# A change to a kernel

A Trainium2 kernel in raw Bass. Each change is traced through the code before it is run; then its result is given, and at the end why.

## The inputs

From the reference program:

~~~python
kernel_name = 'mk_decoder_postln_d2_seqx_r8_daa6f8'
~~~

The reference program's inputs, by name, type and shape:

~~~text
x: float32 [64, 64, 128]
ctx_1024: float32 [64, 64, 128]
mask_BxS2_bk0: bool [64, 64]
L0_attn_Wq: float32 [128, 128]
L0_attn_bq: float32 [128]
L0_attn_Wk: float32 [128, 128]
L0_attn_bk: float32 [128]
L0_attn_Wv: float32 [128, 128]
L0_attn_bv: float32 [128]
L0_attn_Wo: float32 [128, 128]
L0_attn_bo: float32 [128]
L0_attn_rel_bias: float32 [16, 257]
L0_xattn_Wq: float32 [128, 128]
L0_xattn_Wk: float32 [128, 128]
L0_xattn_Wv: float32 [128, 128]
L0_xattn_Wo: float32 [128, 128]
L0_ffn_Ws1: float32 [128, 64]
L0_ffn_Ws2: float32 [64, 128]
L0_ffn_W1: float32 [8, 128, 64]
L0_ffn_W2: float32 [8, 64, 128]
L0_ffn_Wr: float32 [128, 8]
L1_attn_proj_mat: float32 [8, 128]
L1_attn_Wq: float32 [128, 128]
L1_attn_bq: float32 [128]
L1_attn_Wk: float32 [128, 128]
L1_attn_bk: float32 [128]
L1_attn_Wv: float32 [128, 128]
L1_attn_bv: float32 [128]
L1_attn_Wo: float32 [128, 128]
L1_attn_bo: float32 [128]
L1_xattn_g1: float32 [128]
L1_xattn_b1: float32 [128]
L1_xattn_g2: float32 [128]
L1_xattn_b2: float32 [128]
L1_xattn_Wq: float32 [128, 1024]
L1_xattn_Wkv: float32 [128, 2048]
L1_xattn_Wout: float32 [1024, 128]
L1_ffn_norm1_w: float32 [128]
L1_ffn_w1: float32 [512, 128]
L1_ffn_act_scale: float32 [1]
L1_ffn_act_bias: float32 [1]
L1_ffn_norm2_w: float32 [512]
L1_ffn_w2: float32 [128, 512]
~~~

## The kernel

This version passes the check below. Parts that the changes do not touch are left out, as marked.

~~~python
from contextlib import ExitStack
import numpy as np
import concourse.bass as bass
from concourse import mybir
F32 = mybir.dt.float32
BF16 = mybir.dt.bfloat16
I32 = mybir.dt.int32
ALU = mybir.AluOpType
ACT = mybir.ActivationFunctionType
AX = mybir.AxisListType
P = 128
S = 64
B = 64
H = 16
DH = 8
NT = B * S // P
T = 4
G = NT // T
GB = 2 * T
PAIRS = H // 2
VW = 2 * DH + 2
# ... lines 22 to 31 left out
def columns(widths):
    at, where = 0, {}
    for name, width in widths.items():
        where[name] = (at, at + width)
        at += width
    return where, at
class Count:
    def __init__(self, i, per):
        self.i, self.per = i, per
    def __call__(self, n):
        assert 1 <= n <= self.per
        return self.i * self.per + n
class Chain:
    def __init__(self, eng, sem, i, per):
        self.eng, self.sem, self.at, self.n = eng, sem, Count(i, per), 0
    def __call__(self, ins):
        self.n += 1
        ins.then_inc(self.sem, 1)
        self.eng.wait_ge(self.sem, self.at(self.n))
class Norm:
    def __init__(self, sb):
        self.sums, self.stats, self.moments = sb("sums", [P, T, P]), sb("stats", [P, T, 6]), sb("mom", [P, T, 2])
def residual_group(nc, c, norm, step, i, branch, x):
    step(nc.vector.tensor_tensor(norm.sums[:, :, :], branch, x, ALU.add))
    for t in range(T):
        last = nc.vector.bn_stats(norm.stats[:, t, :], norm.sums[:, t, :])
    step(last)
    nc.vector.tensor_scalar(c["stream"][:, bass.ds(i * T, T), :], norm.sums[:, :, :], 1.0, None, ALU.mult)
    for t in range(T):
        last = nc.vector.bn_aggr(norm.moments[:, t, :], norm.stats[:, t, :])
    step(last)
    return keep_moments(nc, c, norm, i)
def keep_moments(nc, c, norm, i):
    return nc.vector.tensor_scalar(c["moments"][:, bass.ds(i * T, T), :], norm.moments[:, :, :], 1.0, None, ALU.mult)
# ... lines 66 to 402 stand in the diff
        last = nc.vector.tensor_scalar(xs[:, t, :], c["stream"][:, bass.ds(tile, 1), :], c["moments"][:, bass.ds(tile, 1), 0],
                                       c["rstd"][:, bass.ds(tile, 1)], ALU.subtract, ALU.mult)
    return last
def experts_phase(nc, ctx, c, name):
    sb = lambda n, shape, dt=F32: ctx.enter_context(nc.sbuf_tensor(f"{name}_{n}", shape, dt))
    s = {n: c["sem"](f"{name}_{n}") for n in (
        "staged xT_ps xT_sb logits_ps pad_zero gap expgap prob up pick relu_done gated hidden down_ps down_sb y_ps "
        "steps router_steps").split()}
    w, ps = c["w"], c["psum"]
    E, F = 8, 64
    C = E * F // P
    xs, xT, norm = sb("xs", [P, T, P]), sb("xT", [P, T * P]), Norm(sb)
    logits, best, gap = sb("logits", [P, T, E]), sb("best", [P, T, E]), sb("gap", [P, T])
    chosen, prob = sb("chosen", [P, T, E]), sb("prob", [P, T, E, F], BF16)
    relu, gated, hid = sb("relu", [P, 2, T * P]), sb("gated", [P, 2, T * P]), sb("hid", [P, C + 1, T * P])
    yT = sb("yT", [P, T * P])
    with nc.Block() as block:
        @block.tensor
        def _(pe):
            def columns_of(g):
                pe.wait_ge(s["staged"], Count(g, 1)(1))
                for t in range(T):
                    last = nc.tensor.transpose(ps[:, 0, t * P:(t + 1) * P], xs[:, t, :], c["const"]("ident"))
                last.then_inc(s["xT_ps"], 1)
            def route(g):
                pe.wait_ge(s["xT_sb"], Count(g, 1)(1))
                for t in range(T):
                    last = nc.tensor.matmul(ps[:, 1, t * E:(t + 1) * E], xT[:, t * P:(t + 1) * P], w("e_wr"), start=True, stop=True)
                last.then_inc(s["logits_ps"], 1)
            def raise_(g, n):
                if n >= 2:
                    pe.wait_ge(s["relu_done"], Count(g, C + 1)(n - 1))
                rows = P if n < C else F
                nc.tensor.matmul(ps[0:rows, 2 + n % 2, :], w("e_w1")[:, n * P:n * P + rows], xT[:, :],
                                 start=True, stop=True).then_inc(s["up"], 1)
            def pick(g, n):
                if n == 0:
                    pe.wait_ge(s["prob"], Count(g, 1)(1))
# ... lines 441 to 454 left out
            def main(g, ahead):
# ... lines 456 to 471 left out
                    last = nc.tensor.transpose(ps[:, 7, t * P:(t + 1) * P], yT[:, t * P:(t + 1) * P], c["const"]("ident"))
# ... lines 473 to 481 left out
        def _(act):
            def columns_of(g):
                act.wait_ge(s["xT_ps"], Count(g, 1)(1))
                nc.scalar.copy(xT[:, :], ps[:, 0, :]).then_inc(s["xT_sb"], 1)
            def exponent(g):
                act.wait_ge(s["gap"], Count(g, 1)(1))
                nc.scalar.activation(gap[:, :], gap[:, :], ACT.Exp).then_inc(s["expgap"], 1)
            def relu_of(g, n):
                rows = P if n < C else F
# ... lines 491 to 493 left out
                nc.scalar.activation(relu[0:rows, n % 2, :], ps[0:rows, 2 + n % 2, :], ACT.Relu).then_inc(s["relu_done"], 1)
# ... lines 495 to 501 left out
            def main(g, ahead):
# ... lines 503 to 512 left out
                nc.scalar.copy(yT[:, :], ps[:, 6, :]).then_inc(s["down_sb"], 1)
# ... lines 514 to 522 left out
        def _(dve):
            nc.vector.memset(hid[:, C, :], 0.0).then_inc(s["pad_zero"], 1)
            def stage(g):
                stage_tiles(nc, c, xs, g).then_inc(s["staged"], 1)
                dve.wait_ge(s["staged"], Count(g, 1)(1))
                nc.vector.tensor_scalar(c["stream"][:, bass.ds(g * T, T), :], xs[:, :, :], 1.0, None, ALU.mult)
            def route(g):
                step = Chain(dve, s["router_steps"], g, 5)
# ... lines 531 to 535 left out
                nc.vector.tensor_tensor(gap[:, :], best[:, :, 1], best[:, :, 0], ALU.subtract).then_inc(s["gap"], 1)
# ... lines 537 to 541 left out
                nc.vector.tensor_tensor(prob[:, :, :, :], chosen[:, :, :].unsqueeze(3).to_broadcast([P, T, E, F]),
                                        gap[:, :].unsqueeze(2).unsqueeze(3).to_broadcast([P, T, E, F]), ALU.mult).then_inc(s["prob"], 1)
            def main(g, ahead):
# ... lines 545 to 562 left out
def fourier_phase(nc, ctx, c, name):
    sb = lambda n, shape, dt=F32: ctx.enter_context(nc.sbuf_tensor(f"{name}_{n}", shape, dt))
    s = {n: c["sem"](f"{name}_{n}") for n in (
        "consts lifted staged based xT_ps xT_sb k_ps k_sb v_ps v_sb q_ps q_sb z_ps reduced rounded wrapped feats kv_ps kv_sb kvT_ps kvT_sb o_ps o_sb "
        "y_ps yT_sb yt_ps steps out_read").split()}
    w, ps = c["w"], c["psum"]
    ident = c["const"]("ident")
# ... lines 570 to 579 left out
    xs, xT = sb("xs", [P, T, P]), sb("xT", [P, T * P])
    stats = sb("stats", [P, T, 6])
# ... lines 582 to 602 left out
    with nc.Block() as block:
        @block.tensor
        def _(pe):
            def columns_of(g):
                pe.wait_ge(s["staged"], g + 1)
                if g >= 1:
                    pe.wait_ge(s["kvT_sb"], 2 * g)
                for t in range(T):
                    last = nc.tensor.transpose(ps[:, 6, t * P:(t + 1) * P], xs[:, t, :], ident)
                last.then_inc(s["xT_ps"], 1)
            def keys_and_values(g):
                pe.wait_ge(s["xT_sb"], g + 1)
                nc.tensor.matmul(ps[:, 7, :], w("f_wk"), xT[:, :], start=True, stop=True).then_inc(s["k_ps"], 1)
                for t in range(T):
                    last = nc.tensor.matmul(ps[:, 6, t * P:(t + 1) * P], xT[:, t * P:(t + 1) * P], w("f_wv"), start=True, stop=True)
                last.then_inc(s["v_ps"], 1)
            def queries(g):
                pe.wait_ge(s["k_sb"], g + 1)
                nc.tensor.matmul(ps[:, 7, :], w("f_wq"), xT[:, :], start=True, stop=True).then_inc(s["q_ps"], 1)
            def angles(N):
# ... lines 623 to 629 left out
                for q in range(2):
                    out = ps[:, 2 * (N % 2) + q, :]
                    rows = slice(S * q, S * q + S)
# ... lines 633 to 639 left out
            def key_values(N):
                g, n = divmod(N, UPG)
                t, u = divmod(n, KU)
                if n == 0:
                    pe.wait_ge(s["v_sb"], g + 1)
# ... lines 645 to 683 left out
            def combine(g):
# ... lines 685 to 687 left out
                for batch in range(4):
                    for q in range(Q4):
                        at = (batch * Q4 + q) * P
# ... lines 691 to 735 left out
        def _(act):
# ... lines 737 to 740 left out
            def columns_of(g):
                act.wait_ge(s["xT_ps"], g + 1)
                nc.scalar.copy(xT[:, :], ps[:, 6, :]).then_inc(s["xT_sb"], 1)
# ... lines 744 to 807 left out
        def _(dve):
# ... lines 809 to 811 left out
            def keys(g):
                dve.wait_ge(s["k_ps"], g + 1)
                nc.vector.tensor_scalar(kT[:, :], ps[:, 7, :], turn_scale, kb[:, :], ALU.mult, ALU.add).then_inc(s["k_sb"], 1)
            def values(g):
                dve.wait_ge(s["v_ps"], g + 1)
                for n in range(4):
                    odd, b = divmod(n, 2)
                    half = slice(b * S, (b + 1) * S)
# ... lines 820 to 846 left out
            def residual(g):
# ... lines 848 to 850 left out
                nc.vector.tensor_tensor(x, ps[:, 7, :].rearrange("p (t d) -> p t d", d=P), x, ALU.add).then_inc(s["out_read"], 1)
# ... lines 852 to 883 left out
                    last = nc.gpsimd.tensor_scalar(xs[:, t, :], c["stream"][:, tile, :], c["moments"][:, tile, 0:1],
                                                   c["rstd"][:, tile:tile + 1], ALU.subtract, ALU.mult)
                last.then_inc(s["staged"], 1)
                pool.wait_ge(s["staged"], g + 1)
                nc.gpsimd.tensor_tensor(c["stream"][:, g * T:(g + 1) * T, :], xs[:, :, :],
                                        w("f_bo").unsqueeze(1).to_broadcast([P, T, P]), ALU.add).then_inc(s["based"], 1)
def latents_bitlinear_phase(nc, ctx, c, name, out):
    sb = lambda n, shape, dt=F32: ctx.enter_context(nc.sbuf_tensor(f"{name}_{n}", shape, dt))
    s = {n: c["sem"](f"{name}_{n}") for n in (
        "mats_in mask_in ab_ps ab_sb stats2 root2 prep mags mag_ps wsteps quant "
        "ctx_in0 ctx_in1 scaled prep0 prep1 prep2 staged latT_ps XT_sb XT16 X_ps X_sb th_ps th_sb rough top scores exped sums sums_read recip share00 share01 share10 share11 "
        "px_ps px_sb y_ps yT_sb yt_ps out_read var1 root1 x_ready x_ps xiT_sb deq1 h_ps r_sb squared hh ss2 root2b hn q_ready q_ps hiT_sb "
        "d_ps d_read var3 root3 normed stored0 stored1 steps asteps").split()}
    w, ps = c["w"], c["psum"]
    stream, moments, rstd, momc = c["stream"], c["moments"], c["rstd"], c["ctx_moments"]
    ident, ident16 = c["const"]("ident"), c["ident16"]
    out = out.rearrange("(n k) s d -> (k s) n d", k=2)
    QB = 4
    Q = B // QB
    TQ = 2
# ... lines 904 to 908 left out
    keep, drop, bias = sb("keep", [P, NT]), sb("drop", [P, NT]), sb("bias", [P, B])
# ... lines 910 to 913 left out
    with ExitStack() as early:
# ... lines 915 to 918 left out
        with nc.Block() as block:
# ... lines 920 to 924 left out
            def _(pe):
# ... lines 926 to 928 left out
                for h in range(H):
                    if h == 8:
                        pe.wait_ge(s["ab_sb"], 4)
                    par = h % 2
                    r = slice(par * S, par * S + S)
                    at = (h % 8 // 2) * P
# ... lines 935 to 939 left out
            def _(act):
                for q in range(2):
                    act.wait_ge(s["ab_ps"], q + 1)
                    for par in range(2):
                        heads = slice(8 * q + par, 8 * q + 8, 2)
                        nc.scalar.activation(A[:, heads, :], ps[:, par, :].rearrange("p (h d) -> p h d", d=P), ACT.Copy,
                                             scale=0.125).then_inc(s["ab_sb"], 1)
# ... lines 947 to 987 left out
    X = sb("X", [P, 2, QB, P])
    th, th16 = sb("th", [P, 2, QB, H, S]), sb("th16", [P, 2, QB, H, S], BF16)
    top = sb("top", [P, 4, PAIRS], BF16)
    prob = sb("prob", [P, 4, 2, 512])
    recip, turned, small = sb("recip", [P, 2, 512]), sb("turned", [P, 512]), sb("small", [P, 16])
# ... lines 993 to 995 left out
    stats, mom1, mom3 = sb("stats", [P, TQ, 6]), sb("mom1", [P, TQ, 2]), sb("mom3", [P, TQ, 2])
# ... lines 997 to 1053 left out
            def scores(b):
                q, k = divmod(b, QB)
                if b >= 1:
                    pe.wait_ge(s["exped"], b)
                pe.wait_ge(s["th_sb"], QB * (q + 1))
                for n in range(2):
                    nc.tensor.matmul(ps[:, SC + n, :], XT[:, q % 3, k, :, :], th[:, q % 2, k, 8 * n:8 * n + 8, :], start=True, stop=False)
# ... lines 1061 to 1196 left out
            def exponent(b):
                act.wait_ge(s["scores"], b + 1)
                if b >= 4:
                    act.wait_ge(s["px_ps"], b - 3)
                    act.wait_ge(s["sums"], b // 2 - 1)
                nc.scalar.activation(prob[:, b % 4, :, :], ps[:, SC:SC + 2, :], ACT.Exp, bias=bias[:, b:b + 1]).then_inc(s["exped"], 1)
# ... lines 1203 to 1236 left out
            def measure(q):
                act.wait_ge(s["hh"], q + 1)
                for t in range(TQ):
                    last = nc.scalar.activation(r[:, t, :], hh[:, t, :], ACT.Square, accum_out=ss2[:, t:t + 1])
                last.then_inc(s["ss2"], 1)
# ... lines 1242 to 1280 left out
            def step(ins):
                count[0] += 1
                ins.then_inc(s["steps"], 1)
                dve.wait_ge(s["steps"], count[0])
# ... lines 1285 to 1314 left out
            def divide(b):
                q, k = divmod(b, QB)
                dve.wait_ge(s["px_ps"], b + 1)
                dve.wait_ge(s[f"share{b % 2}{b // 2 % 2}"], 128 * (b // 4 + 1))
                if k == 0 and q >= 2:
                    dve.wait_ge(s["y_ps"], q - 1)
                nc.vector.tensor_tensor(px[:, q % 2, :, k, :], ps[:, GA:GA + 2, :].rearrange("p a (h s) -> p (a h) s", s=S),
                                        share[:, (b // 2) % 2, b % 2, :, :].rearrange("p a (h s) -> p (a h) s", s=S),
                                        ALU.mult).then_inc(s["px_sb"], 1)
            def residual(q):
                x = stream[:, TQ * q:TQ * q + TQ, :]
                dve.wait_ge(s["yt_ps"], q + 1)
                nc.vector.tensor_tensor(x, ps[:, SC, 0:256].rearrange("p (t d) -> p t d", d=P), x, ALU.add).then_inc(s["out_read"], 1)
# ... lines 1328 to 1453 left out
                nc.gpsimd.tensor_tensor(cx[:, :, :], gx[:, 0, :, :], gx[:, 1, :, :], ALU.add).then_inc(s["staged"], 1)
# ... lines 1455 to 1466 left out
    var_ready = c["sem"](f"{name}_var_ready")
    root_ready = c["sem"](f"{name}_root_ready")
    rstd = c["rstd"]
# ... lines 1470 to 1476 left out
            nc.vector.tensor_scalar(rstd[:, :], c["moments"][:, :, 1], LN_EPS, None, ALU.add).then_inc(var_ready, 1)
# ... lines 1478 to 1483 left out
def build(nc, ins, out):
# ... lines 1485 to 1488 left out
    with ExitStack() as ctx:
        sb = lambda n, shape, dt=F32: ctx.enter_context(nc.sbuf_tensor(n, shape, dt))
        late, const = sb("late_weights", [P, n_w - n_early]), sb("const", [P, n_c])
# ... lines 1492 to 1494 left out
        taken = []
        def semaphore(n):
            taken.append(nc.alloc_semaphore(name=n))
# ... lines 1498 to 1502 left out
        c = {
            "sem": semaphore,
            "w": weight, "const": lambda n: const[:, slice(*where_c[n])],
            "stream": sb("stream", [P, NT, P]), "moments": sb("moments", [P, NT, 2]), "rstd": sb("rstd", [P, NT]),
            "ctx_moments": sb("ctx_moments", [P, NT, 2]),
            "bq_scaled": sb("bq_scaled", [P, 1]), "ident16": sb("ident16", [P, P], BF16),
            "psum": ctx.enter_context(nc.psum_tensor("psum", [P, 8, 512], F32)),
# ... lines 1510 to 1515 left out
        c["relbias"] = early_room.enter_context(nc.sbuf_tensor("relbias", [P, H, S], F32))
# ... lines 1517 to 1549 left out
    rows = lambda v: np.broadcast_to(np.reshape(v, (1, -1)), (P, np.size(v)))
    turned = lambda wt: wt.reshape(H, 2, DH // 2, P)[:, ::-1].reshape(P, P).T
# ... lines 1552 to 1564 left out
    wo = np.zeros((4, 4, 4, 4, DH, P), np.float32)
# ... lines 1566 to 1597 left out
def kernel(**inputs):
# ... lines 1599 to 1602 left out
    ins = {n: nc.dram_tensor(f"in_{n}", a.shape, mybir.dt.from_np(a.dtype), kind="ExternalInput").ap() for n, a in arrays.items()}
# ... lines 1604 to 1606 left out
~~~

## The check

Each version is built for the chip and then run in the instruction-level simulator with its race detector on. The run must end, and the outputs must be finite and agree with the reference within bounds. A version can fail by a data race, a semaphore race, a deadlock, NaN or inf, wrong values, a read of memory that it has not written, or a refusal by the build. The simulator fills memory that was never written with NaN and refuses most reads of bytes that still belong to an earlier tile.

## Change 1, to the kernel above

~~~diff
--- before.py
+++ after.py
@@ -66,337 +66,366 @@
 def attention_phase(nc, ctx, c, name, cross):
     sb = lambda n, shape, dt=F32: ctx.enter_context(nc.sbuf_tensor(f"{name}_{n}", shape, dt))
     sem = lambda n: c["sem"](f"{name}_{n}")
-    w = c["w"]
-    k = c["const"]
+    w, k = c["w"], c["const"]
     stream, moments, rstd, ps = c["stream"], c["moments"], c["rstd"], c["psum"]
+    ident, ident16 = k("ident"), c["ident16"]
     pre = "c_" if cross else "a_"
     scale = float(DH) ** -0.5
-    xs = sb("xs", [P, T, P])
-    xT = sb("xT", [P, T * P])
-    QT = sb("QT", [P, T * P])
-    KT = sb("KT", [P, T * P])
+    D = NT // 2
+    W = 2 * P
+    BD = 4
+    CTX_RING, V_RING = 3, 3
+    IN, IN2, TURNED, PV, OUT = 2, 3, 4, 6, 7
+    xT, QT, KT = sb("xT", [P, W]), sb("QT", [P, 2, W]), sb("KT", [P, 2, W])
     KX = sb("KX", [P, 2, 2, H // 2, S])
-    V2 = sb("V2", [P, GB, PAIRS, VW])
-    prob = sb("prob", [P, 2, H, S])
-    probT = sb("probT", [P, 2, PAIRS, P])
-    top = sb("top", [P, 2, H], F32 if cross else BF16)
-    inv = sb("inv", [P, 2, H])
-    ao = sb("ao", [P, 2, P])
-    aoT = sb("aoT", [P, 2, P])
-    norm = Norm(sb)
+    V2 = sb("V2", [P, V_RING, BD, PAIRS, VW])
+    prob, probT = sb("prob", [P, 2, H, S]), sb("probT", [P, 2, PAIRS, P])
+    top, inv = sb("top", [P, 2, H], BF16), sb("inv", [P, 2, H])
+    ao, aoT = sb("ao", [P, 2, P]), sb("aoT", [P, 2, P])
+    stats = sb("stats", [P, 2, 6])
     if cross:
-        cs = sb("cs", [P, T, P])
-        cT = sb("cT", [P, T * P])
-        ropes = sb("ropes", [P, 4, T * P])
-        cstats, cmoments = sb("cstats", [P, T, 6]), sb("cmoments", [P, T, 2])
-    names = ("staged xT_ps xT_sb proj_ps proj_sb v_ps v_sb kx scores softening shifted exped pT_ps pT_sb pv_ps inverse "
-             "ao_ready aoT_ps aoT_sb out_ps steps v_zero v_ones").split()
-    s = {n: sem(n) for n in names + ("ctx_in cT_sb cT_ps roped ctx_read measured moments_kept taken".split() if cross else [])}
+        cs, cT = sb("cs", [P, CTX_RING, 2, P]), sb("cT", [P, W])
+        ropes, cstats = sb("ropes", [P, 4, W]), sb("cstats", [P, 2, 6])
+    names = ("xT_ps xT_sb proj_ps proj_sb v_ps v_sb kx scores softened tops pT_ps pT_sb pv_ps inverse ao_ready aoT_ps aoT_sb "
+             "out_ps out_read measured v_zero v_ones").split()
+    if cross:
+        names += "ctx_in0 ctx_in1 ctx_in2 staged ctx_stats ctx_measured cT_sb roped".split()
+    else:
+        names += ["based"]
+    s = {n: sem(n) for n in names}
     with nc.Block() as block:
         if cross:
             @block.sync
             def _(sp):
-                sp.dma_start(cs[:, :, :], c["ctx"][:, 0:T, :]).then_inc(s["ctx_in"], 16)
-                for i in range(1, G):
-                    sp.wait_ge(s["cT_ps"], i)
-                    sp.wait_ge(s["ctx_read"], i)
-                    sp.dma_start(cs[:, :, :], c["ctx"][:, bass.ds(i * T, T), :]).then_inc(s["ctx_in"], 16)
+                for d in range(D):
+                    if d >= CTX_RING:
+                        sp.wait_ge(s["xT_ps"], d - CTX_RING + 1)
+                        sp.wait_ge(s["ctx_stats"], d - CTX_RING + 1)
+                    sp.dma_start(cs[:, d % CTX_RING, :, :], c["ctx"][:, 2 * d:2 * d + 2, :]).then_inc(s[f"ctx_in{d % CTX_RING}"], 16)
         @block.tensor
         def _(pe):
-            def columns_of(g):
-                pe.wait_ge(s["staged"], Count(g, 1)(1))
-                for t in range(T):
-                    last = nc.tensor.transpose(ps[:, 0, t * P:(t + 1) * P], xs[:, t, :], k("ident"))
+            def columns_of(d):
+                if d >= 1:
+                    pe.wait_ge(s["v_sb"], d)
+                if cross:
+                    pe.wait_ge(s["staged"], d + 1)
+                for t in range(2):
+                    last = nc.tensor.transpose(ps[:, IN, t * P:(t + 1) * P], stream[:, 2 * d + t, :], ident)
+                if cross:
+                    pe.wait_ge(s[f"ctx_in{d % CTX_RING}"], 16 * (d // CTX_RING + 1))
+                    for t in range(2):
+                        last = nc.tensor.transpose(ps[:, IN, W + t * P:W + (t + 1) * P], cs[:, d % CTX_RING, t, :], ident)
                 last.then_inc(s["xT_ps"], 1)
+            def project_in(d):
+                pe.wait_ge(s["xT_sb"], d + 1)
                 if cross:
-                    pe.wait_ge(s["ctx_in"], Count(g, 16)(16))
-                    for t in range(T):
-                        last = nc.tensor.transpose(ps[:, 1, t * P:(t + 1) * P], cs[:, t, :], k("ident"))
-                    last.then_inc(s["cT_ps"], 1)
-            def project_in(g):
-                pe.wait_ge(s["xT_sb"], Count(g, 1)(1))
+                    pe.wait_ge(s["cT_sb"], d + 1)
+                    if d >= 1:
+                        pe.wait_ge(s["roped"], d)
+                    nc.tensor.matmul(ps[:, IN, 0:W], w("c_wq"), xT[:, :], start=True, stop=True)
+                    nc.tensor.matmul(ps[:, IN, W:2 * W], w("c_wqr"), xT[:, :], start=True, stop=True)
+                    nc.tensor.matmul(ps[:, IN2, 0:W], w("c_wk"), cT[:, :], start=True, stop=True)
+                    last = nc.tensor.matmul(ps[:, IN2, W:2 * W], w("c_wkr"), cT[:, :], start=True, stop=True)
+                else:
+                    if d >= 1:
+                        pe.wait_ge(s["proj_sb"], 2 * d)
+                    nc.tensor.matmul(ps[:, IN2, 0:W], w("a_wk"), xT[:, :], start=True, stop=True)
+                    last = nc.tensor.matmul(ps[:, IN2, W:2 * W], w("a_wq"), xT[:, :], start=True, stop=True)
+                last.then_inc(s["proj_ps"], 1)
+            def values(d):
                 if cross:
-                    pe.wait_ge(s["cT_sb"], Count(g, 1)(1))
-                    for bank, (weight, columns) in enumerate((("c_wq", xT), ("c_wqr", xT), ("c_wk", cT), ("c_wkr", cT))):
-                        last = nc.tensor.matmul(ps[:, bank, :], w(weight), columns[:, :], start=True, stop=True)
+                    pe.wait_ge(s["roped"], d + 1)
                 else:
-                    nc.tensor.matmul(ps[:, 1, :], w("a_wq"), xT[:, :], start=True, stop=True)
-                    last = nc.tensor.matmul(ps[:, 0, :], w("a_wk"), xT[:, :], start=True, stop=True)
-                last.then_inc(s["proj_ps"], 1)
-            def values(g):
-                if cross:
-                    pe.wait_ge(s["roped"], Count(g, 1)(1))
-                for b in range(GB):
+                    pe.wait_ge(s["xT_sb"], d + 1)
+                for b in range(BD):
                     for par in range(2):
-                        last = nc.tensor.matmul(ps[par * S:(par + 1) * S, 2 + b // 4, (b % 4) * P:(b % 4 + 1) * P],
+                        last = nc.tensor.matmul(ps[par * S:(par + 1) * S, IN, b * P:(b + 1) * P],
                                                 (cT if cross else xT)[:, b * S:(b + 1) * S], w(pre + "wv"), start=True, stop=True)
                 last.then_inc(s["v_ps"], 1)
-            def scores(g, t):
-                tile = Count(g, T)
-                pe.wait_ge(s["kx"], tile(t + 1))
-                if t == 0:
-                    pe.wait_ge(s["proj_sb"], Count(g, 2)(2))
-                elif t == 1:
-                    pe.wait_ge(s["v_sb"], Count(g, 1)(1))
-                else:
-                    pe.wait_ge(s["shifted"] if cross else s["softening"], tile(t - 1))
+            def scores(n):
+                d, t = divmod(n, 2)
+                pe.wait_ge(s["kx"], n + 1)
+                pe.wait_ge(s["proj_sb"], 2 * d + 2)
+                if n >= 1:
+                    pe.wait_ge(s["softened"], n)
                 for b in range(2):
                     for half in range(2):
                         rows = slice(half * S, half * S + S)
-                        last = nc.tensor.matmul(
-                            ps[b * S:(b + 1) * S, 2 * (t % 2) + half, :], QT[rows, t * P + b * S:t * P + (b + 1) * S],
-                            KX[rows, t % 2, b, :, :], start=True, stop=True)
+                        last = nc.tensor.matmul(ps[b * S:(b + 1) * S, half, :], QT[rows, d % 2, t * P + b * S:t * P + (b + 1) * S],
+                                                KX[rows, n % 2, b, :, :], start=True, stop=True)
                 last.then_inc(s["scores"], 1)
-            def turn_probs(g, t):
-                if cross:
-                    pe.wait_ge(s["exped"], Count(g, T)(t + 1))
-                else:
-                    pe.wait_ge(s["softening"], Count(g, T)(t + 1))
-                if t >= 1:
-                    pe.wait_ge(s["pT_sb"], Count(g, T)(t))
+            def turn_probs(n):
+                pe.wait_ge(s["softened"], n + 1)
+                if n >= 1:
+                    pe.wait_ge(s["pT_sb"], n)
                 for j in range(PAIRS):
-                    last = nc.tensor.matmul(ps[:, 4 + j // 4, (j % 4) * P:(j % 4 + 1) * P], prob[:, t % 2, 2 * j:2 * j + 2, :],
-                                            k("ident"), is_transpose=True, start=(cross or j % 4 == 0), stop=cross)
-                if not cross:
-                    pe.wait_ge(s["shifted"], Count(g, T)(t + 1))
-                    for h in range(H):
-                        j, rows = h // 2, slice(h % 2 * S, h % 2 * S + S)
-                        last = nc.tensor.matmul(ps[rows, 4 + j // 4, (j % 4) * P:(j % 4 + 1) * P],
-                                                top[:, t % 2, h:h + 1].to_broadcast([P, S]),
-                                                c["ident16"][:, :], start=False, stop=(h % 8 >= 6))
+                    nc.tensor.matmul(ps[:, TURNED + j // 4, (j % 4) * P:(j % 4 + 1) * P], prob[:, n % 2, 2 * j:2 * j + 2, :], ident,
+                                     is_transpose=True, start=(j % 4 == 0), stop=False)
+                pe.wait_ge(s["tops"], n + 1)
+                for h in range(H):
+                    j, rows = h // 2, slice(h % 2 * S, h % 2 * S + S)
+                    last = nc.tensor.matmul(ps[rows, TURNED + j // 4, (j % 4) * P:(j % 4 + 1) * P],
+                                            top[:, n % 2, h:h + 1].to_broadcast([P, S]), ident16[:, :], start=False, stop=(h % 8 >= 6))
                 last.then_inc(s["pT_ps"], 1)
-            def turn_out(g, t):
-                pe.wait_ge(s["ao_ready"], Count(g, T)(t + 1))
-                nc.tensor.transpose(ps[:, 6, 256:256 + P], ao[:, t % 2, :], k("ident")).then_inc(s["aoT_ps"], 1)
-            def project_out(g, t):
-                pe.wait_ge(s["aoT_sb"], Count(g, T)(t + 1))
-                last = nc.tensor.matmul(ps[:, 7, t * P:(t + 1) * P], aoT[:, t % 2, :], w(pre + "wo"), start=True, stop=True)
-                if t == T - 1:
-                    last.then_inc(s["out_ps"], 1)
-            def weigh(g, t):
-                pe.wait_ge(s["pT_sb"], Count(g, T)(t + 1))
+            def weigh(n):
+                d, t = divmod(n, 2)
+                pe.wait_ge(s["v_sb"], d + 1)
+                pe.wait_ge(s["pT_sb"], n + 1)
+                if n >= 1:
+                    pe.wait_ge(s["ao_ready"], n)
                 for j in range(PAIRS):
                     for b in range(2):
-                        last = nc.tensor.matmul(ps[b * S:(b + 1) * S, 6, j * VW:(j + 1) * VW],
-                                                probT[:, t % 2, j, b * S:(b + 1) * S],
-                                                V2[:, 2 * t + b, j, :], start=True, stop=True)
+                        last = nc.tensor.matmul(ps[b * S:(b + 1) * S, PV, j * VW:(j + 1) * VW], probT[:, n % 2, j, b * S:(b + 1) * S],
+                                                V2[:, d % V_RING, 2 * t + b, j, :], start=True, stop=True)
                 last.then_inc(s["pv_ps"], 1)
-            def main(g, ahead):
-                for t in range(T):
-                    turn_probs(g, t)
-                    if t == T - 2 and ahead:
-                        columns_of(g + 1)
-                    if t + 2 < T:
-                        scores(g, t + 2)
-                    if t == T - 1 and ahead and cross:
-                        project_in(g + 1)
-                    if t >= 1:
-                        turn_out(g, t - 1)
-                    if t == T - 1 and ahead and not cross:
-                        values(g + 1)
-                    if t >= 1:
-                        project_out(g, t - 1)
-                    if t == T - 2 and ahead and not cross:
-                        project_in(g + 1)
-                    weigh(g, t)
-                if ahead and cross:
-                    values(g + 1)
-                turn_out(g, T - 1)
-                project_out(g, T - 1)
-                if ahead:
-                    scores(g + 1, 0)
-                    scores(g + 1, 1)
+            def turn_out(n):
+                pe.wait_ge(s["ao_ready"], n + 1)
+                if n >= 1:
+                    pe.wait_ge(s["aoT_sb"], n)
+                nc.tensor.transpose(ps[:, PV, 256:256 + P], ao[:, n % 2, :], ident).then_inc(s["aoT_ps"], 1)
+            def project_out(n):
+                pe.wait_ge(s["aoT_sb"], n + 1)
+                if n >= 4:
+                    pe.wait_ge(s["out_read"], n // 2 - 1)
+                nc.tensor.matmul(ps[:, OUT, n % 4 * P:(n % 4 + 1) * P], aoT[:, n % 2, :], w(pre + "wo"), start=True, stop=True
+                                 ).then_inc(s["out_ps"], 1)
             pe.wait_ge(s["v_ones"], 1)
             columns_of(0)
             project_in(0)
+            scores(0)
             values(0)
-            scores(0, 0)
-            scores(0, 1)
-            for g in range(0, G - 1):
-                main(g, True)
-            main(G - 1, False)
+            columns_of(1)
+            scores(1)
+            project_in(1)
+            values(1)
+            for n in range(NT):
+                d = n // 2 + 2
+                turn_probs(n)
+                if n % 2 == 0 and d < D:
+                    columns_of(d)
+                if n >= 1:
+                    turn_out(n - 1)
+                if n + 2 < NT:
+                    scores(n + 2)
+                if n % 2 == 1 and d < D:
+                    values(d)
+                if n >= 1:
+                    project_out(n - 1)
+                if n % 2 == 0 and d < D:
+                    project_in(d)
+                weigh(n)
+            turn_out(NT - 1)
+            project_out(NT - 1)
         @block.scalar
         def _(act):
-            def columns_of(g):
-                act.wait_ge(s["xT_ps"], Count(g, 1)(1))
-                nc.scalar.copy(xT[:, :], ps[:, 0, :]).then_inc(s["xT_sb"], 1)
+            def columns_of(d):
+                act.wait_ge(s["xT_ps"], d + 1)
+                if d >= 1:
+                    act.wait_ge(s["v_ps"], d)
+                    act.wait_ge(s["proj_ps"], d)
+                nc.scalar.copy(xT[:, :], ps[:, IN, 0:W]).then_inc(s["xT_sb"], 1)
                 if cross:
-                    act.wait_ge(s["cT_ps"], Count(g, 1)(1))
-                    nc.scalar.copy(cT[:, :], ps[:, 1, :]).then_inc(s["cT_sb"], 1)
-            def project_in(g):
-                if not cross:
-                    act.wait_ge(s["proj_ps"], Count(g, 1)(1))
-                    nc.scalar.activation(KT[:, :], ps[:, 0, :], ACT.Identity, bias=w("a_bk")).then_inc(s["proj_sb"], 1)
-                    nc.scalar.activation(QT[:, :], ps[:, 1, :], ACT.Identity, bias=c["bq_scaled"][:, :],
-                                         scale=scale).then_inc(s["proj_sb"], 1)
-            def exponent(g, t):
-                act.wait_ge(s["shifted"], Count(g, T)(t + 1))
-                nc.scalar.activation(prob[:, t % 2, :, :], prob[:, t % 2, :, :], ACT.Exp, scale=scale).then_inc(s["exped"], 1)
-            def turned_probs(g, t):
-                act.wait_ge(s["pT_ps"], Count(g, T)(t + 1))
-                turned = ps[:, 4:6, :].rearrange("p a (b q) -> p (a b) q", b=4)
-                if cross:
-                    nc.scalar.copy(probT[:, t % 2, :, :], turned).then_inc(s["pT_sb"], 1)
-                else:
-                    nc.scalar.activation(probT[:, t % 2, :, :], turned, ACT.Exp).then_inc(s["pT_sb"], 1)
-            def turned_out(g, t):
-                act.wait_ge(s["aoT_ps"], Count(g, T)(t + 1))
-                nc.scalar.copy(aoT[:, t % 2, :], ps[:, 6, 256:256 + P]).then_inc(s["aoT_sb"], 1)
-            def main(g, ahead):
-                for t in range(T):
-                    turned_probs(g, t)
-                    if t == T - 2 and ahead:
-                        columns_of(g + 1)
-                    if t >= 1:
-                        turned_out(g, t - 1)
-                    if cross and t + 1 < T:
-                        exponent(g, t + 1)
-                    if t == T - 2 and ahead:
-                        project_in(g + 1)
-                turned_out(g, T - 1)
-                if cross and ahead:
-                    exponent(g + 1, 0)
+                    nc.scalar.copy(cT[:, :], ps[:, IN, W:2 * W]).then_inc(s["cT_sb"], 1)
+            def project_in(d):
+                act.wait_ge(s["proj_ps"], d + 1)
+                if d >= 2:
+                    act.wait_ge(s["kx"], 2 * d - 2)
+                    act.wait_ge(s["scores"], 2 * d - 2)
+                nc.scalar.activation(KT[:, d % 2, :], ps[:, IN2, 0:W], ACT.Identity, bias=w("a_bk")).then_inc(s["proj_sb"], 1)
+                nc.scalar.activation(QT[:, d % 2, :], ps[:, IN2, W:2 * W], ACT.Identity, bias=c["bq_scaled"][:, :],
+                                     scale=scale).then_inc(s["proj_sb"], 1)
+            def keep_scores(n):
+                act.wait_ge(s["scores"], n + 1)
+                if n >= 2:
+                    act.wait_ge(s["pT_ps"], n - 1)
+                    act.wait_ge(s["tops"], n - 1)
+                nc.scalar.copy(prob[:, n % 2, :, :], ps[:, 0:2, :].rearrange("p a (h q) -> p (a h) q", q=S)).then_inc(s["softened"], 1)
+            def exponent(n):
+                act.wait_ge(s["pT_ps"], n + 1)
+                if n >= 2:
+                    act.wait_ge(s["pv_ps"], n - 1)
+                turned = ps[:, TURNED:TURNED + 2, :].rearrange("p a (b q) -> p (a b) q", b=4)
+                nc.scalar.activation(probT[:, n % 2, :, :], turned, ACT.Exp, scale=scale if cross else 1.0).then_inc(s["pT_sb"], 1)
+            def turned_out(n):
+                act.wait_ge(s["aoT_ps"], n + 1)
+                if n >= 2:
+                    act.wait_ge(s["out_ps"], n - 1)
+                nc.scalar.copy(aoT[:, n % 2, :], ps[:, PV, 256:256 + P]).then_inc(s["aoT_sb"], 1)
             columns_of(0)
-            project_in(0)
             if cross:
-                exponent(0, 0)
-            for g in range(0, G - 1):
-                main(g, True)
-            main(G - 1, False)
+                keep_scores(0)
+            else:
+                project_in(0)
+            columns_of(1)
+            if cross:
+                keep_scores(1)
+            else:
+                project_in(1)
+            for n in range(NT):
+                d = n // 2 + 2
+                exponent(n)
+                if n % 2 == 0 and d < D:
+                    columns_of(d)
+                if n >= 1:
+                    turned_out(n - 1)
+                if cross and n + 2 < NT:
+                    keep_scores(n + 2)
+                if not cross and n % 2 == 0 and d < D:
+                    project_in(d)
+            turned_out(NT - 1)
         @block.vector
         def _(dve):
-            def stage(g):
-                for t in range(T):
-                    tile = g * T + t
-                    last = nc.vector.tensor_scalar(xs[:, t, :], stream[:, bass.ds(tile, 1), :],
-                                                   moments[:, bass.ds(tile, 1), 0], rstd[:, bass.ds(tile, 1)],
+            def stage(d):
+                for tile in (2 * d, 2 * d + 1):
+                    last = nc.vector.tensor_scalar(stream[:, tile, :], stream[:, tile, :], moments[:, tile, 0:1], rstd[:, tile:tile + 1],
                                                    ALU.subtract, ALU.mult)
                 last.then_inc(s["staged"], 1)
-                dve.wait_ge(s["staged"], Count(g, 1)(1))
-                if cross:
-                    nc.vector.tensor_scalar(stream[:, bass.ds(g * T, T), :], xs[:, :, :], 1.0, None, ALU.mult)
-                else:
-                    nc.vector.tensor_tensor(stream[:, bass.ds(g * T, T), :], xs[:, :, :],
-                                            w("a_bo").unsqueeze(1).to_broadcast([P, T, P]), ALU.add)
-            def measure(g):
-                dve.wait_ge(s["ctx_in"], Count(g, 16)(16))
-                dve.sem_inc(s["taken"], 1)
-                for t in range(T):
-                    last = nc.vector.bn_stats(cstats[:, t, :], cs[:, t, :])
-                last.then_inc(s["ctx_read"], 1)
-                dve.wait_ge(s["ctx_read"], Count(g, 1)(1))
-                dve.sem_inc(s["taken"], 1)
-                for t in range(T):
-                    last = nc.vector.bn_aggr(cmoments[:, t, :], cstats[:, t, :])
-                last.then_inc(s["measured"], 1)
-                dve.wait_ge(s["measured"], Count(g, 1)(1))
-                nc.vector.tensor_scalar(c["ctx_moments"][:, bass.ds(g * T, T), :], cmoments[:, :, :], 1.0, None, ALU.mult
-                                        ).then_inc(s["moments_kept"], 1)
-            def rope(g):
-                dve.wait_ge(s["proj_ps"], Count(g, 1)(1))
+            def measure(d):
+                dve.wait_ge(s[f"ctx_in{d % CTX_RING}"], 16 * (d // CTX_RING + 1))
+                if d >= 1:
+                    dve.wait_ge(s["ctx_measured"], d)
+                for t in range(2):
+                    last = nc.vector.bn_stats(cstats[:, t, :], cs[:, d % CTX_RING, t, :])
+                last.then_inc(s["ctx_stats"], 1)
+                dve.wait_ge(s["ctx_stats"], d + 1)
+                for t in range(2):
+                    last = nc.vector.bn_aggr(c["ctx_moments"][:, 2 * d + t, :], cstats[:, t, :])
+                last.then_inc(s["ctx_measured"], 1)
+            def rope(d):
+                dve.wait_ge(s["proj_ps"], d + 1)
+                if d >= 1:
+                    dve.wait_ge(s["proj_sb"], 2 * d)
                 for n, tab in enumerate(("cos", "sin", "cos", "sin")):
                     last = nc.vector.tensor_tensor(
-                        ropes[:, n, :].rearrange("p (b s) -> p b s", s=S), ps[:, n, :].rearrange("p (b s) -> p b s", s=S),
-                        k(tab).unsqueeze(1).to_broadcast([P, GB, S]), ALU.mult)
+                        ropes[:, n, :].rearrange("p (b s) -> p b s", s=S),
+                        ps[:, IN + n // 2, n % 2 * W:(n % 2 + 1) * W].rearrange("p (b s) -> p b s", s=S),
+                        k(tab).unsqueeze(1).to_broadcast([P, BD, S]), ALU.mult)
                 last.then_inc(s["roped"], 1)
-            def values(g):
-                dve.wait_ge(s["v_ps"], Count(g, 1)(1))
-                for q in range(2):
-                    for par in range(2):
-                        src = ps[par * S:(par + 1) * S, 2 + q, :].rearrange("p (b j e d) -> p b j e d", b=4, e=2, d=DH)[:, :, :, par, :]
-                        dst = V2[par * S:(par + 1) * S, 4 * q:4 * q + 4, :, par * DH:(par + 1) * DH]
-                        if cross:
-                            last = nc.vector.tensor_copy(dst, src)
-                        else:
-                            bv = w("a_bv")[par * S:(par + 1) * S, :].rearrange("p (j e d) -> p j e d", e=2, d=DH)[:, :, par, :]
-                            last = nc.vector.tensor_tensor(dst, src, bv.unsqueeze(1).to_broadcast([S, 4, PAIRS, DH]), ALU.add)
+            def values(d):
+                dve.wait_ge(s["v_ps"], d + 1)
+                if d >= V_RING:
+                    dve.wait_ge(s["pv_ps"], 2 * (d - V_RING) + 2)
+                for par in range(2):
+                    rows = slice(par * S, par * S + S)
+                    src = ps[rows, IN, :].rearrange("p (b j e d) -> p b j e d", b=BD, e=2, d=DH)[:, :, :, par, :]
+                    dst = V2[rows, d % V_RING, :, :, par * DH:(par + 1) * DH]
+                    if cross:
+                        last = nc.vector.tensor_copy(dst, src)
+                    else:
+                        bv = w("a_bv")[rows, :].rearrange("p (j e d) -> p j e d", e=2, d=DH)[:, :, par, :]
+                        last = nc.vector.tensor_tensor(dst, src, bv.unsqueeze(1).to_broadcast([S, BD, PAIRS, DH]), ALU.add)
                 last.then_inc(s["v_sb"], 1)
-            def soften(g, t):
-                step = Chain(dve, s["softening"], g * T + t, 1)
-                dve.wait_ge(s["scores"], Count(g, T)(t + 1))
-                if t >= 2:
-                    dve.wait_ge(s["pT_ps"], Count(g, T)(t - 1))
-                sc = ps[:, 2 * (t % 2):2 * (t % 2) + 2, :].rearrange("p a (h q) -> p (a h) q", q=S)
+            def soften(n):
                 if not cross:
-                    step(nc.vector.tensor_tensor(prob[:, t % 2, :, :], sc, c["relbias"][:, :, :], ALU.add))
-                    nc.vector.tensor_reduce(top[:, t % 2, :], prob[:, t % 2, :, :], AX.X, ALU.max, negate=True
-                                            ).then_inc(s["shifted"], 1)
-                    return
-                step(nc.vector.tensor_reduce(top[:, t % 2, :], sc, AX.X, ALU.max))
-                nc.vector.tensor_tensor(prob[:, t % 2, :, :], sc, top[:, t % 2, :].unsqueeze(2).to_broadcast([P, H, S]),
-                                        ALU.subtract).then_inc(s["shifted"], 1)
-            def divide(g, t):
-                dve.wait_ge(s["pv_ps"], Count(g, T)(t + 1))
-                pv = ps[:, 6, 0:PAIRS * VW].rearrange("p (j v) -> p j v", v=VW)
-                nc.vector.reciprocal(inv[:, t % 2, :].rearrange("p (j e) -> p j e", e=2), pv[:, :, 2 * DH:VW]
-                                     ).then_inc(s["inverse"], 1)
-                dve.wait_ge(s["inverse"], Count(g, T)(t + 1))
+                    dve.wait_ge(s["scores"], n + 1)
+                    if n >= 2:
+                        dve.wait_ge(s["pT_ps"], n - 1)
+                    nc.vector.tensor_tensor(prob[:, n % 2, :, :], ps[:, 0:2, :].rearrange("p a (h q) -> p (a h) q", q=S),
+                                            c["relbias"][:, :, :], ALU.add).then_inc(s["softened"], 1)
+                dve.wait_ge(s["softened"], n + 1)
+                if n >= 2:
+                    dve.wait_ge(s["pT_ps"], n - 1)
+                nc.vector.tensor_reduce(top[:, n % 2, :], prob[:, n % 2, :, :], AX.X, ALU.max, negate=True).then_inc(s["tops"], 1)
+            def divide(n):
+                dve.wait_ge(s["pv_ps"], n + 1)
+                if n >= 2:
+                    dve.wait_ge(s["aoT_ps"], n - 1)
+                pv = ps[:, PV, 0:PAIRS * VW].rearrange("p (j v) -> p j v", v=VW)
+                nc.vector.reciprocal(inv[:, n % 2, :].rearrange("p (j e) -> p j e", e=2), pv[:, :, 2 * DH:VW]).then_inc(s["inverse"], 1)
+                dve.wait_ge(s["inverse"], n + 1)
                 nc.vector.tensor_tensor(
-                    ao[:, t % 2, :].rearrange("p (j e d) -> p j e d", e=2, d=DH),
+                    ao[:, n % 2, :].rearrange("p (j e d) -> p j e d", e=2, d=DH),
                     pv[:, :, 0:2 * DH].rearrange("p j (e d) -> p j e d", e=2),
-                    inv[:, t % 2, :].rearrange("p (j e) -> p j e", e=2).unsqueeze(3).to_broadcast([P, PAIRS, 2, DH]),
+                    inv[:, n % 2, :].rearrange("p (j e) -> p j e", e=2).unsqueeze(3).to_broadcast([P, PAIRS, 2, DH]),
                     ALU.mult).then_inc(s["ao_ready"], 1)
-            def main(g, ahead):
-                for t in range(T):
-                    if t + 2 < T:
-                        soften(g, t + 2)
-                    if t == T - 1 and ahead and cross:
-                        rope(g + 1)
-                    divide(g, t)
-                    if t == 0 and ahead:
-                        stage(g + 1)
-                    if t == 1 and ahead and cross:
-                        measure(g + 1)
-                if ahead:
-                    values(g + 1)
-                dve.wait_ge(s["out_ps"], Count(g, 1)(1))
-                residual_group(nc, c, norm, Chain(dve, s["steps"], g, 3), g, ps[:, 7, :].rearrange("p (t d) -> p t d", d=P),
-                               stream[:, bass.ds(g * T, T), :])
-                if ahead:
-                    soften(g + 1, 0)
-                    soften(g + 1, 1)
-            nc.vector.memset(V2[:, :, :, :], 0.0).then_inc(s["v_zero"], 1)
+            def residual(d):
+                x = stream[:, 2 * d:2 * d + 2, :]
+                dve.wait_ge(s["out_ps"], 2 * d + 2)
+                if cross:
+                    dve.wait_ge(s["staged"], d + 1)
+                    dve.wait_ge(s["xT_ps"], d + 1)
+                else:
+                    dve.wait_ge(s["based"], d + 1)
+                if d >= 1:
+                    dve.wait_ge(s["measured"], 2 * d)
+                at = 2 * d % 4 * P
+                nc.vector.tensor_tensor(x, ps[:, OUT, at:at + W].rearrange("p (t d) -> p t d", d=P), x, ALU.add).then_inc(s["out_read"], 1)
+                dve.wait_ge(s["out_read"], d + 1)
+                for t in range(2):
+                    last = nc.vector.bn_stats(stats[:, t, :], stream[:, 2 * d + t, :])
+                last.then_inc(s["measured"], 1)
+                dve.wait_ge(s["measured"], 2 * d + 1)
+                for t in range(2):
+                    last = nc.vector.bn_aggr(moments[:, 2 * d + t, :], stats[:, t, :])
+                last.then_inc(s["measured"], 1)
+            if cross:
+                stage(0)
+                stage(1)
+            nc.vector.memset(V2[:, :, :, :, :], 0.0).then_inc(s["v_zero"], 1)
             dve.wait_ge(s["v_zero"], 1)
-            nc.vector.memset(V2[0:S, :, :, 2 * DH:2 * DH + 1], 1.0)
-            nc.vector.memset(V2[S:P, :, :, 2 * DH + 1:VW], 1.0).then_inc(s["v_ones"], 1)
+            nc.vector.memset(V2[0:S, :, :, :, 2 * DH:2 * DH + 1], 1.0)
+            nc.vector.memset(V2[S:P, :, :, :, 2 * DH + 1:VW], 1.0).then_inc(s["v_ones"], 1)
             dve.wait_ge(s["v_ones"], 1)
-            stage(0)
             if cross:
                 rope(0)
+                stage(2)
                 measure(0)
+            soften(0)
             values(0)
-            soften(0, 0)
-            soften(0, 1)
-            for g in range(0, G - 1):
-                main(g, True)
-            main(G - 1, False)
+            if cross:
+                rope(1)
+            soften(1)
+            values(1)
+            if cross:
+                measure(1)
+                measure(2)
+            for n in range(NT):
+                d = n // 2 + 2
+                if n >= 1:
+                    divide(n - 1)
+                if n % 2 == 0 and cross and d + 1 < D:
+                    stage(d + 1)
+                if n % 2 == 1 and cross and d < D:
+                    rope(d)
+                if n + 2 < NT:
+                    soften(n + 2)
+                if n % 2 == 0 and cross and d + 1 < D:
+                    measure(d + 1)
+                if n % 2 == 1 and d < D:
+                    values(d)
+                if n % 2 == 1 and n >= 3:
+                    residual((n - 3) // 2)
+            divide(NT - 1)
+            residual(D - 1)
         @block.gpsimd
         def _(pool):
-            def keys(g, t):
-                if t == 0:
-                    if cross:
-                        pool.wait_ge(s["roped"], Count(g, 1)(1))
-                        nc.gpsimd.tensor_tensor(KT[:, :], ropes[:, 2, :], ropes[:, 3, :], ALU.add).then_inc(s["proj_sb"], 1)
-                        nc.gpsimd.tensor_tensor(QT[:, :], ropes[:, 0, :], ropes[:, 1, :], ALU.add).then_inc(s["proj_sb"], 1)
-                    pool.wait_ge(s["proj_sb"], Count(g, 2)(1))
-                if t >= 2:
-                    pool.wait_ge(s["scores"], Count(g, T)(t - 1))
+            def queries_and_keys(d):
+                pool.wait_ge(s["roped"], d + 1)
+                if d >= 2:
+                    pool.wait_ge(s["kx"], 2 * d - 2)
+                    pool.wait_ge(s["scores"], 2 * d - 2)
+                nc.gpsimd.tensor_tensor(KT[:, d % 2, :], ropes[:, 2, :], ropes[:, 3, :], ALU.add).then_inc(s["proj_sb"], 1)
+                nc.gpsimd.tensor_tensor(QT[:, d % 2, :], ropes[:, 0, :], ropes[:, 1, :], ALU.add).then_inc(s["proj_sb"], 1)
+            def keys(n):
+                d, t = divmod(n, 2)
+                pool.wait_ge(s["proj_sb"], 2 * d + 1)
+                if n >= 2:
+                    pool.wait_ge(s["scores"], n - 1)
                 nc.gpsimd.tensor_tensor(
-                    KX[:, t % 2, :, :, :],
-                    KT[:, t * P:(t + 1) * P].rearrange("p (b s) -> p b s", s=S).unsqueeze(2).to_broadcast([P, 2, H // 2, S]),
+                    KX[:, n % 2, :, :, :],
+                    KT[:, d % 2, t * P:(t + 1) * P].rearrange("p (b s) -> p b s", s=S).unsqueeze(2).to_broadcast([P, 2, H // 2, S]),
                     k("halfmask").unsqueeze(1).unsqueeze(3).to_broadcast([P, 2, H // 2, S]), ALU.mult).then_inc(s["kx"], 1)
-            def main(g, ahead):
-                for t in range(2, T):
-                    keys(g, t)
-                if ahead:
-                    pool.wait_ge(s["scores"], Count(g, T)(T))
-                    keys(g + 1, 0)
-                    keys(g + 1, 1)
-            keys(0, 0)
-            keys(0, 1)
-            for g in range(0, G - 1):
-                main(g, True)
-            main(G - 1, False)
+            def with_bias(d):
+                pool.wait_ge(s["xT_ps"], d + 1)
+                nc.gpsimd.tensor_tensor(stream[:, 2 * d:2 * d + 2, :], stream[:, 2 * d:2 * d + 2, :],
+                                        w("a_bo").unsqueeze(1).to_broadcast([P, 2, P]), ALU.add).then_inc(s["based"], 1)
+            for d in range(D):
+                if cross:
+                    queries_and_keys(d)
+                keys(2 * d)
+                keys(2 * d + 1)
+                if not cross:
+                    with_bias(d)
 def stage_tiles(nc, c, xs, i):
     for t in range(T):
         tile = i * T + t
~~~

### Trace

1. The diff, in order.
 - Setup: groups of four tiles become pairs, so D = 16, W = 256, BD = 4. `xs` and `Norm` go. `QT`, `KT` get two slots, `V2` three, `cs` three. Banks: scores 0-1, IN 2, IN2 3, TURNED 4-5, PV 6, OUT 7.
 - SP: a ring of three context loads on `ctx_in0..2`.
 - PE: all functions are renumbered by tile n or pair d, with a new prologue and loop.
 - ACT: `keep_scores` copies raw cross scores; `exponent` serves both phases.
 - DVE: `stage` in place and cross only; new `measure`, `rope`, `values`, `soften`, `residual`.
 - Pool: `queries_and_keys`, `keys`, `with_bias`.

2. Space and semaphores. `V2` grows from 4608 to 6912 bytes per partition, while `xs` (2048), half of `xT` (1024) and the norm buffers go; in cross, `ropes` halves from 8192 to 4096. The base names fall from 23 to 22 and the cross names from 31 to 30. Neither total grows.

3. Does self-attention lose a needed normalisation? The old `stage` used `moments` and `rstd` there too; now PE transposes `stream` directly. The initial moments and phase order are left out. The printed lines do not contradict a first layer on raw input, so no fault is established.

4. Context ring. d=3 loads slot 0 after `xT_ps` >= 1 and `ctx_stats` >= 1, both following the readers of d=0 and their waits for 16. The next wait is 32. At d=15, slot 0 waits for 13 on both and serves the users of d=12. One load at a time uses each semaphore, which the Trainium skill's DMA page asks for.

5. Bank 2 in self: the transposes of pair 0 give `xT_ps` 1, ACT copies, `values(0)` waits `xT_sb` 1, DVE reads and `columns_of(1)` waits `v_sb` 1. In cross, `project_in` waits `cT_sb`, `values` waits `roped`, and `columns_of` waits `v_sb`. Bank 3 waits `proj_sb` 2d in self and `roped` d in cross. Ordered.

6. `xT`, `cT`: ACT waits `v_ps` d and `proj_ps` d before overwriting. `ropes` waits `proj_sb` 2d. For d=2, `KT` and `QT` slot 0 wait `kx` 2 and `scores` 2, exactly the uses by pair 0. `KX` for n=2 waits `scores` 1. Covered.

7. Softmax. Scores n+1 wait `softened` n+1, attached to the instruction that reads banks 0-1. `prob[n % 2]` waits `pT_ps` n-1; cross also waits `tops` n-1. The negative maximum in bf16 is added for every key of a query and head, so its rounding cancels in the division. `start=(j % 4 == 0)` clears each bank once, and later matmuls accumulate on fp32 transposes. The old self branch had this form; cross now adds `scale` in Exp over an unscaled sum. The arithmetic holds.

8. Deadlock, first trips in cross: rope(0), scores(0), `keep_scores(0)` giving `softened` 1, values(0), `columns_of(1)`, scores(1), `project_in(1)`, rope(1). At n=0 PE needs `v_sb` 2 and `staged` 3; DVE supplies both before its loop. Scores(2) needs `proj_sb` 4, following rope(1). At n=1 DVE divides 0, ropes 2, softens 3, then takes values 2; PE already issued `project_in(2)` and next issues scores(3), values(2). At n=31 no new pair is begun. No cycle appears, and self has the same shape with fewer waits.

9. V ring: `values(3)` waits `pv_ps` 2, so pair 0 is finished. At d=15 it waits 26, which covers tiles 24 and 25. `probT`, `ao` and `aoT` wait respectively for `pv_ps`, `aoT_ps` and `out_ps` n-1. Their slots are safe.

10. Bank 6: `turn_out(n-1)` waits `ao_ready` n, `project_out(n-1)` waits `aoT_sb` n, and only then comes `weigh(n)`. DVE and ACT never read it while PE writes, although they use different columns.

11. Bank 7. `project_out` writes column block `n % 4`, guarded by `if n >= 4: pe.wait_ge(s["out_read"], n // 2 - 1)`. `residual(d)` waits `out_ps` 2d+2 and reads 256 columns of the same bank. Can tile 2 be projected while residual(0) reads? `project_out(2)` has no `out_read` wait. It needs `aoT_sb` 3, hence divide(2), which DVE runs before residual(0). Residual(0) needs only `out_ps` 2. DVE's preceding `values(3)` waits `v_ps` 4, but PE issues `values(3)` before `project_out(2)`. Nothing orders the PE write at columns 256:384 with the DVE read at 0:256.

12. Another trip: `project_out(4)` waits `out_read` 1, while residual(1), released at `out_ps` 4, supplies `out_read` 2. The same gap recurs. `project_out(3)` is ordered because divide(3) follows residual(0) on DVE. At the tail, n=31, DVE runs divide(30) and then residual(14) at once, with `out_ps` 30 already reachable. PE needs only divide(30), the transpose and ACT's copy before `project_out(30)` writes bank 7; it waits `out_read` 14, met by residual(13). The two can come close in time.

13. The halves share no bytes, but the Trainium skill's PSUM page states that TensorE writing and VectorE reading one bank and quadrant together is a collision even at disjoint columns. Both accesses cover all 128 partitions.

14. Residual state: `based` or `staged`, plus `xT_ps`, orders the stream; `measured` 2d and 2d+1 order `stats`. Pool's bias add waits `xT_ps`. These close.

15. Values, liveness and byte-level reuse hold in the printed lines. The open fault is bank 7 between `project_out(2d+2)` and `residual(d)`, in both phases. The forecast is a PSUM bank conflict, with doubt only about whether disjoint columns whose accesses usually fall apart in time are reported.

Verdict before the run: it fails with a data race (chance of passing: 45 in 100).

### Result

The version failed with a data race.

~~~text
PsumBankConflict: PSUM bank conflict (core 0): DVE READ(psum) and the earlier PE WRITE(psum) both use PSUM bank 7, partitions 0-31, and nothing orders them: the earlier instruction is PE instruction #222 and engine DVE is only synchronized with PE instructions through #221.
Prior Instruction I-365 :  PE Matmult wait:S[a_aoT_sb]>=3 out=[dt.float32@psum_set+3840:[[4096, 128], [1, 128]]] in=[dt.float32@early_weights_set+384:[[5580, 128], [1, 128]], dt.float32@a_aoT_set:[[256, 128], [1, 128]]] start_tensor_calc=True stop_tensor_calc=True tile_size=(128, 128) tile_position=(0, 0)  update:S[a_out_ps]++1
Current Instruction I-2615 : DVE TensorTensor wait:S[a_based]>=1 out=[dt.float32@stream_set:[[4096, 128], [1, 256]]] in=[dt.float32@psum_set+3584:[[4096, 128], [1, 256]], dt.float32@stream_set:[[4096, 128], [1, 256]]] op=AluOpType.add  update:S[a_out_read]++1
~~~

## Trying a fix

Step 11 found it. PE instruction #222, which waits `a_aoT_sb` >= 3, is `project_out(2)` writing bank 7 at offset 3840. The DVE add reading 256 columns from 3584 is `residual(0)`, ordered only through #221, which is `project_out(1)`. The even projection lacks a wait for the preceding pair's `out_read`.

~~~diff
--- before.py
+++ after.py
@@ -186,6 +186,6 @@
             def project_out(n):
                 pe.wait_ge(s["aoT_sb"], n + 1)
-                if n >= 4:
-                    pe.wait_ge(s["out_read"], n // 2 - 1)
+                if n >= 2:
+                    pe.wait_ge(s["out_read"], n // 2)
                 nc.tensor.matmul(ps[:, OUT, n % 4 * P:(n % 4 + 1) * P], aoT[:, n % 2, :], w(pre + "wo"), start=True, stop=True
                                  ).then_inc(s["out_ps"], 1)
~~~

Now `project_out(2d+2)` waits for `out_read` d+1, while `residual(d)` already waits for `out_ps` 2d+2, so bank 7 alternates in both phases. The new risk is a cycle. Residual(d) stands at DVE trip 2d+3, and its predecessors need only PE work issued before `project_out(2d+2)`: the divide, rope, scores and values of that trip. The tail waits for `out_read` 15, given by residual(14). No space or semaphore is added; a fault hidden later in the kernel remains possible. Chance of passing: 87 in 100.

The patched version passed the check.

The run confirms that the added wait clears the conflict and that no deadlock follows in the simulator; the patched version was not run on a chip. The patch cures the fault, giving up the overlap of `project_out(2d+2)` with `residual(d)`. Calling `residual` before `divide(n - 1)` in the DVE loop would also order them. The try misreads #221: `values(d)` stands between `project_out(1)` and `project_out(2)`, so #221 is the last matmul of `values(3)`, which DVE awaits through `v_ps` 4.

## Why change 1 failed

The deciding rule is that two engines may not use one PSUM bank and quadrant unordered, even at disjoint columns; the Trainium skill's PSUM page states it. By that page a real overlap raises `PSUM_COLLISION` and mostly gives the reader wrong data, so the result on a chip can be wrong. Before the change, `out_ps` rose only at `t == T - 1`, and the next group's `divide` followed `residual_group` on DVE, which held back the next write.

The trace in hindsight. The forecast was right. Steps 11 and 13 decided it, and both hold: one finds the missing order, the other supplies the bank rule. A recount agrees with step 2: the base semaphore names go from 23 to 22 (self adds `based`, so it stays at 23) and the cross names from 31 to 30.

The result settles the doubt in step 15 on whether disjoint columns are reported: they are. Step 3 rested on left-out lines about the first layer's input. The patched version leaves that part alone and passed the check. The recurrences in step 12 were not reported, since the run stopped at the first pair; `out_read` >= `n // 2` covers them too.

To carry over. When one PSUM bank is split into column halves so that TensorE can fill one while VectorE drains the other, check the bank as a whole: each matmul into it must be ordered, before or after, against each VectorE read of the same bank and quadrant, although no bytes are shared.
